# A change to a kernel

A Trainium2 kernel in raw Bass. Each change is traced through the code before it is run; then its result is given, and at the end why.

## The inputs

From the reference program:

~~~python
kernel_name = 'mk_early_fusion_d2_tok_img1024_r4_89ab06'
~~~

The reference program's inputs, by name, type and shape:

~~~text
x: float32 [8, 3, 256, 256]
txt: float32 [8, 128, 256]
L0_tok_scharr: float32 [2, 1, 3, 3]
L0_attn_W_Q: float32 [256, 256]
L0_attn_W_K: float32 [256, 256]
L0_attn_W_V: float32 [256, 256]
L0_attn_W_K_prime: float32 [256, 256]
L0_attn_W_O: float32 [256, 256]
L0_attn_alpha: float32 []
L0_ffn_w_gate: float32 [704, 256]
L0_ffn_w_up: float32 [704, 256]
L0_ffn_w_down: float32 [256, 704]
L1_attn_W_emb: float32 [2048, 256]
L1_attn_W_anchor: float32 [64, 64]
L1_attn_W_out: float32 [256, 1024]
L1_attn_b_out: float32 [256]
L1_ffn_w1s: float32 [256, 1024]
L1_ffn_w2s: float32 [256, 1024]
L1_ffn_w3s: float32 [1024, 256]
L1_ffn_W1: float32 [8, 256, 1024]
L1_ffn_W2: float32 [8, 256, 1024]
L1_ffn_W3: float32 [8, 1024, 256]
L1_ffn_Wg: float32 [256, 8]
~~~

## The kernel

This version passes the check below. Parts that the changes do not touch are left out, as marked.

~~~python
from contextlib import ExitStack
import concourse.bass as bass
from concourse import mybir
F32 = mybir.dt.float32
BF16 = mybir.dt.bfloat16
U32 = mybir.dt.uint32
I32 = mybir.dt.int32
ALU = mybir.AluOpType
ACT = mybir.ActivationFunctionType
AX = mybir.AxisListType
P = 128
B = 8
C = 256
KC = C // P
IMG = 256
TXT = 128
T = IMG + TXT
TT = T // P
# ... lines 19 to 22 left out
    def __init__(self, G, nc, name, per=0):
        self.sem = nc.alloc_semaphore(name=name)
        G["semaphores"].append(self.sem)
        self.per = per
    def at(self, i, n):
        return i * self.per + n
# ... lines 29 to 32 left out
def wait_all(eng, *waits):
    values = [eng.snap(eng.to_reg(signal.at(i, n))) for signal, i, n in waits]
    for (signal, _, _), value in zip(waits, values):
        eng.wait_ge(signal.sem, value)
# ... lines 37 to 46 left out
def constants(nc, ctx, G):
    G["ident"] = ctx.enter_context(nc.sbuf_tensor("ident", [P, P], F32))
    G["eps"] = ctx.enter_context(nc.sbuf_tensor("eps", [P, 1], F32))
    G["h"] = ctx.enter_context(nc.sbuf_tensor("h", [P, NT, C], F32))
    G["mv"] = ctx.enter_context(nc.sbuf_tensor("mv", [P, NT, 2], F32))
    G["rstd"] = ctx.enter_context(nc.sbuf_tensor("rstd", [P, NT], F32))
    G["bn"] = ctx.enter_context(nc.sbuf_tensor("bn", [P, NT, 6], F32))
# ... lines 54 to 65 left out
    step.did(dve.tensor_reduce(amax, src, AX.X, ALU.max, apply_absolute_value=True))
# ... lines 67 to 89 left out
def tokenize(nc, G, x, txt, scharr, wgate, wup, wdown, fp4_dram):
    ident, h, eps = G["ident"], G["h"], G["eps"]
    OFFS = (-1, 0, 1, 1 - P, P - 1)
    with ExitStack() as ctx:
        def sb(name, shape, dt=F32):
            return ctx.enter_context(nc.sbuf_tensor(name, shape, dt))
        def sig(name, per=0):
            return Signal(G, nc, name, per)
# ... lines 98 to 108 left out
        ps = ctx.enter_context(nc.psum_tensor("ps_tok", [P, 4, 512], F32))
# ... lines 110 to 118 left out
        with nc.Block() as block:
            @block.sync
            def _(sp):
# ... lines 122 to 126 left out
                for n, w in enumerate((wgate, wup)):
# ... lines 128 to 136 left out
                for n in range(2):
                    sp.wait_ge(wstep.sem, wstep.at(2 * n + 2, 0))
                    s = slice(n * W0 // 2, (n + 1) * W0 // 2)
# ... lines 140 to 144 left out
            def _(pool):
                pool.memset(ident[:], 0.0).then_inc(masks_done.sem, 1)
                pool.memset(masks[:], 0.0).then_inc(masks_done.sem, 1)
                pool.wait_ge(masks_done.sem, 2)
                pool.affine_select(ident[:], ident[:], [[-1, P]], ALU.not_equal, 1.0, base=0,
                                   channel_multiplier=1).then_inc(ident_done.sem, 1)
                for n, off in enumerate(OFFS):
                    pool.affine_select(masks[:, n], masks[:, n], [[-1, P]], ALU.not_equal, 1.0, base=-off,
                                       channel_multiplier=1).then_inc(masks_done.sem, 1)
                pool.wait_ge(ident_done.sem, 1)
            @block.vector
            def _(dve):
# ... lines 157 to 166 left out
                for f in range(2):
                    for kx in range(3):
# ... lines 169 to 171 left out
                        dve.tensor_scalar(main, masks[:, 0], tap(0), None, ALU.mult).then_inc(bands_done.sem, 1)
                        dve.tensor_scalar(band[:, f, kx, 1], masks[:, 3], tap(2), None, ALU.mult).then_inc(bands_done.sem, 1)
                        dve.tensor_scalar(band[:, f, kx, 2], masks[:, 4], tap(0), None, ALU.mult).then_inc(bands_done.sem, 1)
                        n += 3
                        for ky in (1, 2):
                            dve.wait_ge(bands_done.sem, n)
                            dve.scalar_tensor_tensor(main, masks[:, ky], tap(ky), main, ALU.mult, ALU.add
# ... lines 179 to 181 left out
                with dve.Fori(0, B // 2) as i:
                    for u in range(2):
# ... lines 184 to 186 left out
                        dve.tensor_scalar(g, pix[:, u, 0], GRAY[0], None, ALU.mult).then_inc(gray_step[u].sem, 1)
                        for ch in (1, 2):
                            dve.wait_ge(gray_step[u].sem, gray_step[u].at(i, ch))
                            dve.scalar_tensor_tensor(g, pix[:, u, ch], GRAY[ch], g, ALU.mult, ALU.add
# ... lines 191 to 204 left out
            def _(pe):
                pe.wait_ge(bands_done.sem, 30)
                with pe.Fori(0, B // 2) as i:
                    for u in range(2):
                        pe.wait_ge(gray_step[u].sem, gray_step[u].at(i, 3))
                        pe.wait_ge(mag_done[u].sem, mag_done[u].at(i, 0))
                        for f in range(2):
                            out = ps[:, 2 * u + f].rearrange("p (a c) -> p a c", a=2)
                            for kx in range(3):
                                g = gray[:, u, :, kx:kx + IMG]
                                pe.matmul(out, band[:, f, kx, 0], g, start=(kx == 0), stop=False)
                                pe.matmul(out[:, 0], band[:, f, kx, 1], g[:, 1], start=False, stop=False)
                                mm = pe.matmul(out[:, 1], band[:, f, kx, 2], g[:, 0], start=False, stop=(kx == 2))
                        mm.then_inc(edges_done[u].sem, 1)
            @block.scalar
            def _(act):
                with act.Fori(0, B // 2) as i:
                    for u in range(2):
                        act.wait_ge(edges_done[u].sem, edges_done[u].at(i, 1))
                        act.wait_ge(h_done[u].sem, h_done[u].at(i, 0))
                        for f in range(2):
                            act.activation(mag[:, u, f].rearrange("p a c -> p (a c)"), ps[:, 2 * u + f], ACT.Abs,
                                           scale=0.5).then_inc(mag_done[u].sem, 1)
# ... lines 228 to 242 left out
    def scalar(self, act):
        act.wait_ge(self.aggr_done.sem, NT)
        act.activation(self.G["rstd"][:], self.G["mv"][:, :, 1], ACT.Sqrt, bias=self.G["eps"][:]).then_inc(self.root_done.sem, 1)
# ... lines 246 to 253 stand in the diff
    scratch = nc.dram_tensor("parts_dram", [3, 3, C, T], BF16, kind="Internal").ap()
    WQ, WK, WKP, WV, WO = range(5)
    UNITS = H0 * KINDS
# ... lines 257 to 267 stand in the diff
             15: ("project", 3), 16: ("turn_outputs", 2), 17: ("project", 4), 18: ("project", 5),
# ... lines 269 to 278 stand in the diff
              "inputs": 2, "project": 2, None: None}[step]
        if step is None or not {-1: prev, 0: True, 1: more, 2: more2}[of]:
            return None, 0, 0
        return step, n, of
    with ExitStack() as ctx:
        def sb(name, shape, dt=F32):
            return ctx.enter_context(nc.sbuf_tensor(name, shape, dt))
        def sig(name, per=0):
            return Signal(G, nc, name, per)
        wT = sb("wT", [P, 5, KC, C])
        al = sb("al", [P, KINDS])
        xn = sb("xn", [P, TT, C])
        xT = sb("xT", [P, KC, T])
        parts = sb("parts", [P, 3, 3, KC, T], BF16)
        rest = sb("rest", [P, KC, T])
        qs = sb("qs", [P, 2, H0, T], BF16)
        ks = sb("ks", [P, 2, KINDS, H0, T], BF16)
# ... lines 296 to 301 stand in the diff
        y2 = sb("y2", [P, TT, QUAD, D0])
        y = sb("y", [P, TT, C])
        yT = sb("yT", [P, KC, T])
        ps = ctx.enter_context(nc.psum_tensor("ps_a0", [P, 8, 512], F32))
        psf = ps[:].rearrange("p a b -> p (a b)")
# ... lines 307 to 312 stand in the diff
                  .rearrange("p (a c) -> p a c", a=KC) for n in range(5)]
            @block.sync
            def _(sp):
                for n, w in enumerate((wq, wk, wkp, wv, wo)):
# ... lines 317 to 322 stand in the diff
                for n in range(5):
                    for k in range(KC):
                        for a in range(KC):
                            mm = pe.transpose(ps[:, n, k * C + a * P:k * C + (a + 1) * P],
                                              wn[n][:, a, k * P:(k + 1) * P], ident[:])
                    mm.then_inc(wTd.sem, 1)
            @block.scalar
            def _(act):
                for n in range(5):
                    act.wait_ge(wTd.sem, n + 1)
                    act.copy(wT[:, n].rearrange("p k c -> p (k c)"), ps[:, n]).then_inc(wTe.sem, 1)
                act.wait_ge(wTe.sem, 5)
                norm.scalar(act)
            @block.vector
            def _(dve):
                dve.wait_ge(alpha_in.sem, 16)
                dve.tensor_scalar(al[:, 1:2], al[:, 0:1], -1.0, 1.0, ALU.mult, ALU.add).then_inc(al_done.sem, 1)
                vf = vp[:].rearrange("p b t h e -> p (b t) h e")
                dve.memset(vf[:, :, :, D0:SLOT], 0.0).then_inc(vz.sem, 1)
                dve.wait_ge(vz.sem, 1)
                dve.memset(vf[:, :, :, D0:D0 + 1], 1.0).then_inc(vp_ready.sem, 1)
                norm.vector(dve)
                dve.memset(mx[:], 0.0).then_inc(vz.sem, 1)
                dve.wait_ge(vz.sem, 2)
                dve.wait_ge(vp_ready.sem, 1)
                dve.wait_ge(al_done.sem, 1)
        xn_done, xt_done, xT_done = sig("xn_done", TT), sig("xt_done", KC), sig("xT_done", KC)
# ... lines 350 to 359 stand in the diff
        yt_done, yT_done, op_done, h_done = sig("yt_done", KC), sig("yT_done", KC), sig("op_done", 2), sig("h_done0", 2)
        def for_images(eng, turn):
            turn(0, 0, False, True, True)
# ... lines 363 to 368 left out
        with nc.Block() as block:
            @block.sync
            def _(sp):
                def store_parts(i):
                    for m in range(3):
# ... lines 374 to 397 stand in the diff
                            sp.wait_ge(st_done.sem, st_done.at(i, 0))
                        stacks(i + 1, 1 - b, 1)
                        maxima(i + 1, 1 - b, 0)
                    if more2:
                        wait_all(sp, *((stack_in[1][m], i + 2, 0) for m in range(3)))
                        store_parts(i + 2)
                        wait_all(sp, (st_done, i, HALF))
# ... lines 405 to 410 stand in the diff
                for m in range(3):
                    sp.wait_ge(stack_in[1][m].sem, stack_in[1][m].at(1, 0))
                store_parts(1)
                stacks(1, 1, 0)
# ... lines 415 to 427 stand in the diff
                    pe.wait_ge(xn_done.sem, xn_done.at(i, TT))
                    for t in range(TT):
                        mm = pe.transpose(ps[:, bank, t * P:(t + 1) * P], xn[:, t, k * P:(k + 1) * P], ident[:])
                    mm.then_inc(xt_done.sem, 1)
                def project(i, n, bank=3):
# ... lines 433 to 435 left out
                    for k in range(KC):
                        mm = pe.matmul(ps[:, bank, 0:T], wT[:, m, k, a * P:(a + 1) * P], xT[:, k],
                                       start=(k == 0), stop=(k == KC - 1))
                    mm.then_inc(proj.sem, 1)
                def project_v(i, n, bank=3):
                    for t in range(2 * n, min(2 * n + 2, TT)):
                        for k in range(KC):
                            mm = pe.matmul(ps[:, bank, t % 2 * C:(t % 2 + 1) * C], xT[:, k, t * P:(t + 1) * P],
# ... lines 444 to 475 stand in the diff
                        pe.wait_ge(exp_done.sem, exp_done.at(i, QUAD * (g + 1)))
                        pe.wait_ge(o_done.sem, o_done.at(i, g))
                    for j in range(QUAD):
                        mm = pe.matmul(ps[j * SLOT:(j + 1) * SLOT, 7, 0:T],
                                       vp[:, b, t, g // 2 * QUAD + j], prob[:, g % 2, j, t],
                                       start=(t == 0), stop=(t == TT - 1), tile_position=(0, j * SLOT))
                    if t == TT - 1:
                        mm.then_inc(av_done.sem, 1)
                def turn_outputs(i, g):
                    pe.wait_ge(o_done.sem, o_done.at(i, g + 1))
                    for t in range(TT):
                        mm = pe.transpose(ps[:, 3, t * P:(t + 1) * P], osb[:, g % 2, t * P:(t + 1) * P], ident[:])
                    mm.then_inc(oT_done.sem, 1)
                def turn_y(i, k):
                    pe.wait_ge(y_done.sem, y_done.at(i, GROUPS))
                    for t in range(TT):
                        mm = pe.transpose(ps[:, 3, t * P:(t + 1) * P], y[:, t, k * P:(k + 1) * P], ident[:])
# ... lines 493 to 500 left out
                STEPS = {"turn_outputs": (turn_outputs, y_done), "values": (project_v, v_done),
                         "turn_y": (turn_y, yT_done), "inputs": (turn_inputs, xT_done),
                         "project": (project, parts_done), "output": (output, h_done)}
                def in_bank3(step, i, n, last):
                    if last:
                        signal, image, count = last
                        pe.wait_ge(signal.sem, signal.at(image, count))
                    do, signal = STEPS[step]
                    do(i, n)
                    return signal, i, n + 1
                def turn(i, b, prev, more, more2):
                    last = (y_done, i - 1, GROUPS - 2) if prev else (parts_done, 1, 3 * KC)
# ... lines 513 to 524 stand in the diff
                freed = []
                for e, (step, n) in enumerate(PREPARE + [("values", 0), ("values", 1)]):
                    if e >= 4:
                        signal, count = freed[e - 4]
                        pe.wait_ge(signal.sem, signal.at(0, count))
                    do, signal = STEPS[step]
                    do(0, n, 4 + e % 4)
                    freed.append((signal, n + 1))
                pe.wait_ge(v_done.sem, v_done.at(0, 2))
                last = None
# ... lines 535 to 541 stand in the diff
                last = in_bank3("turn_outputs", i, GROUPS - 2, last)
                for t in range(TT):
                    values(i, 1, GROUPS - 1, t)
                last = in_bank3("turn_outputs", i, GROUPS - 1, last)
# ... lines 546 to 550 left out
            def _(act):
                def copy_inputs(i, k, bank=3):
                    act.wait_ge(xt_done.sem, xt_done.at(i, k + 1))
                    act.copy(xT[:, k], ps[:, bank, 0:T]).then_inc(xT_done.sem, 1)
                def high_part(i, n, bank=3):
# ... lines 556 to 558 left out
                    act.mul(parts[:, n // KC, 0, n % KC], ps[:, bank, 0:T],
                            float(D0) ** -0.5 if n < KC else 1.0).then_inc(hi_done.sem, 1)
                def copy_v(i, b, n, bank=3):
                    act.wait_ge(pv_done.sem, pv_done.at(i, n + 1))
                    t = min(2, TT - 2 * n)
                    act.copy(vp[:, b, 2 * n:2 * n + t, :, 0:D0],
                             ps[:, bank, 0:t * C].rearrange("p (t h d) -> p t h d", t=t, h=H0)).then_inc(v_done.sem, 1)
                def copy_outputs(i, g):
# ... lines 567 to 569 left out
                    act.copy(osb[:, g % 2], ps[:, 7, 0:T]).then_inc(o_done.sem, 1)
                def copy_y(i, k):
                    act.wait_ge(yt_done.sem, yt_done.at(i, k + 1))
                    act.copy(yT[:, k], ps[:, 3, 0:T]).then_inc(yT_done.sem, 1)
                def turn(i, b, prev, more, more2):
                    for v in range(UNITS):
                        g, j = v // QUAD, v % QUAD
# ... lines 577 to 579 left out
                        act.activation(prob[:, g % 2, j], ps[:, 4:7, 0:T], ACT.Exp).then_inc(exp_done.sem, 1)
                        if j == QUAD - 1 and g:
                            copy_outputs(i, g - 1)
                        if v == QUAD - 1 and prev:
                            copy_outputs(i - 1, GROUPS - 1)
                        step, n, of = bank3(v, prev, more, more2)
# ... lines 586 to 606 left out
            def _(dve):
                def inputs(i):
                    if not isinstance(i, int) or i:
                        dve.wait_ge(xt_done.sem, xt_done.at(i, 0))
                    for t in range(TT):
                        n = i * TT + t
                        dve.tensor_scalar(xn[:, t], h[:, n], mv[:, n, 0:1], rstd[:, bass.ds(n, 1)],
                                          ALU.subtract, ALU.mult).then_inc(xn_done.sem, 1)
                def low_parts(i, n, bank=3):
                    m, a = n // KC, n % KC
                    scale = float(D0) ** -0.5 if m == 0 else 1.0
# ... lines 618 to 620 left out
                    dve.scalar_tensor_tensor(rest[:, a], ps[:, bank, 0:T], scale, parts[:, m, 0, a],
                                             ALU.mult, ALU.subtract).then_inc(part_step.sem, 1)
                    dve.wait_ge(part_step.sem, part_step.at(i, 2 * n + 1))
                    dve.tensor_copy(parts[:, m, 1, a], rest[:, a]).then_inc(part_step.sem, 1)
                    dve.wait_ge(part_step.sem, part_step.at(i, 2 * n + 2))
# ... lines 626 to 645 stand in the diff
                    n = 5 * q + 2 * kp
                    o = ps[:, 3, 0:T].rearrange("p (t j e) -> p t j e", t=TT, j=QUAD)
                    to = y[:, :, q * QUAD * D0:(q + 1) * QUAD * D0].rearrange("p t (j d) -> p t j d", j=QUAD)
                    dve.wait_ge(oT_done.sem, oT_done.at(i, g + 1))
# ... lines 650 to 652 left out
                    dve.reciprocal(rec[:], o[:, :, :, D0]).then_inc(y_step.sem, 1)
                    dve.wait_ge(y_step.sem, y_step.at(i, n + 1))
                    dve.tensor_scalar(rec[:], rec[:], al[:, kp:kp + 1], None, ALU.mult).then_inc(y_step.sem, 1)
                    dve.wait_ge(y_step.sem, y_step.at(i, n + 2))
                    over = rec[:].unsqueeze(3).to_broadcast([P, TT, QUAD, D0])
                    if kp == 0:
                        dve.tensor_tensor(to, o[:, :, :, 0:D0], over, ALU.mult).then_inc(y_done.sem, 1)
                    else:
                        dve.tensor_tensor(y2[:], o[:, :, :, 0:D0], over, ALU.mult).then_inc(y_step.sem, 1)
                        dve.wait_ge(y_step.sem, y_step.at(i, n + 3))
                        dve.tensor_tensor(to, to, y2[:], ALU.add).then_inc(y_done.sem, 1)
# ... lines 664 to 669 left out
                def turn(i, b, prev, more, more2):
                    if more2:
                        inputs(i + 2)
                    for v in range(UNITS):
                        if more:
                            ring(i + 1, ring_part(v))
                        step, n, of = bank3(v, prev, more, more2)
# ... lines 677 to 686 left out
                for step, n, entries in first_ring():
                    if step == "project":
                        low_parts(1, n)
                    ring(0, entries)
# ... lines 691 to 695 left out
def ffn0(nc, G, fp4_dram):
    h, mv, rstd, ident = G["h"], G["mv"], G["rstd"], G["ident"]
    with ExitStack() as ctx:
        def sb(name, shape, dt=F32):
            return ctx.enter_context(nc.sbuf_tensor(name, shape, dt))
        def sig(name, per=0):
            return Signal(G, nc, name, per)
        wguT = sb("wguT", [P, 2, KC, PAD0])
        wdT = sb("wdT", [P, IT0, C])
        ps = ctx.enter_context(nc.psum_tensor("ps_f0", [P, 8, 512], F32))
        psf = ps[:].rearrange("p a b -> p (a b)")
        with ExitStack() as own:
            def sb1(name, shape, dt=F32):
                return own.enter_context(nc.sbuf_tensor(name, shape, dt))
# ... lines 710 to 722 left out
            with nc.Block() as block:
                @block.sync
                def _(sp):
                    for n in range(3):
                        s = slice(n * NGU, (n + 1) * NGU)
                        sp.dma_start(wn[:, s], fp4_dram[:, s]).then_inc(w_in[n].sem, 16)
                @block.vector
                def _(dve):
                    norm.vector(dve)
                @block.tensor
                def _(pe):
                    for n, (at, _) in enumerate(moves):
                        bank = n // 4
                        if n % (len(moves) // 3) == 0:
                            pe.wait_ge(w_in[n // (len(moves) // 3)].sem, 16)
                        if n % 4 == 0 and bank >= 8:
                            pe.wait_ge(copied.sem, bank - 7)
                        mm = pe.transpose(ps[:, bank % 8, n % 4 * P:(n % 4 + 1) * P], wn[:, at:at + P], ident[:])
                        if n % 4 == 3:
                            mm.then_inc(turned.sem, 1)
                @block.scalar
                def _(act):
                    n = 0
                    for flat, count in out_flat:
                        for k in range(0, count, 4):
                            act.wait_ge(turned.sem, n + 1)
                            act.copy(flat[:, k * P:(k + 4) * P], ps[:, n % 8]).then_inc(copied.sem, 1)
                            n += 1
                    act.wait_ge(copied.sem, n)
                    norm.scalar(act)
# ... lines 753 to 781 left out
        with nc.Block() as block:
            @block.vector
            def _(dve):
                def spread(x, n):
                    return x.unsqueeze(2).to_broadcast([P, n, BLOCK])
                def quantize(step, src, q, s, n):
                    step.did(dve.tensor_reduce(s[:, 0], src, AX.X, ALU.max, apply_absolute_value=True))
                    step.settle()
                    step.did(dve.scalar_tensor_tensor(s[:, 1], s[:, 0], 1.0 / 6.0, tiny[:, 0:n], ALU.mult, ALU.max))
# ... lines 791 to 805 left out
                def hidden(i, t):
                    for s in range(2):
                        u = 2 * t + s
                        dve.wait_ge(silu_done.sem, silu_done.at(i, u + 1))
                        dve.tensor_tensor(hid[:, t % 2, s * HALF0:(s + 1) * HALF0], gate[:, u % 2], ps[:, 2 * (u % 2) + 1, 0:HALF0],
                                          ALU.mult).then_inc(hid_done.sem, 1)
# ... lines 812 to 838 left out
            def _(pool):
# ... lines 840 to 869 left out
            def _(pe):
# ... lines 871 to 916 left out
            def _(act):
# ... lines 918 to 966 left out
def attention1(nc, G, wemb, wanc, wout, bout, E, w1s, w2s, w3s, W1, W2, W3):
    h, mv, rstd, ident, bn = G["h"], G["mv"], G["rstd"], G["ident"], G["bn"]
    with ExitStack() as ctx:
        def sb(name, shape, dt=F32):
            return ctx.enter_context(nc.sbuf_tensor(name, shape, dt))
        def sig(name, per=0):
            return Signal(G, nc, name, per)
# ... lines 974 to 978 left out
        ps = ctx.enter_context(nc.psum_tensor("ps_a1", [P, 8, 512], F32))
# ... lines 980 to 983 left out
        def half(n):
# ... lines 985 to 987 left out
        with ExitStack() as own:
            def sb1(name, shape, dt=F32):
                return own.enter_context(nc.sbuf_tensor(name, shape, dt))
# ... lines 991 to 1006 left out
            with nc.Block() as block:
                @block.sync
                def _(sp):
                    for n in range(2):
                        sp.dma_start(an2[:, n], wanc).then_inc(an_in.sem, 16)
                    sp.dma_start(we[:], wemb.rearrange("(a p) c -> p a c", p=P)).then_inc(w_in.sem, 16)
                    sp.dma_start(wo_[:], wout.rearrange("(a p) c -> p a c", p=P)).then_inc(w_in.sem, 16)
                    sp.dma_start(bo[:], bout.partition_broadcast(P)).then_inc(bo_in.sem, 16)
                    sp.wait_ge(bo_in.sem, 16)
                @block.vector
                def _(dve):
                    dve.memset(bd[:], 0.0).then_inc(bd_zero.sem, 1)
                    dve.wait_ge(bd_zero.sem, 1)
                    dve.wait_ge(an_t.sem, 1)
                    for a in range(2):
                        for n in range(2):
                            dve.tensor_copy(bd[half(n), a, half(swapped(a, n))], ps[half(n), 7, 0:A1]).then_inc(bd_done.sem, 1)
                    norm.vector(dve)
                    for k in range(KC):
                        dve.wait_ge(sc_done.sem, k + 1)
                        dve.tensor_scalar(wsT[:, k], psf[:, k * ANCH:(k + 1) * ANCH], float(D1) ** -0.5, None, ALU.mult
                                          ).then_inc(sc_copied.sem, 1)
                    dve.wait_ge(sc_copied.sem, KC)
                @block.tensor
                def _(pe):
                    pe.wait_ge(an_in.sem, 32)
                    pe.transpose(ps[:, 7, 0:A1], an2[:].rearrange("p n d -> p (n d)"), ident[0:A1, 0:A1]).then_inc(an_t.sem, 1)
                    pe.wait_ge(w_in.sem, 32)
                    pe.wait_ge(bd_done.sem, 4)
                    for k in range(KC):
                        for a in range(PAIRS):
                            mm = pe.matmul(psf[:, k * ANCH + a * P:k * ANCH + (a + 1) * P], we[:, a, k * P:(k + 1) * P],
                                           bd[:, a % 2], start=True, stop=True)
                        mm.then_inc(sc_done.sem, 1)
                    for n, src in enumerate(moves):
                        bank = n // 4
                        if n % 4 == 0 and bank >= 4:
                            pe.wait_ge(copied.sem, bank - 3)
                        mm = pe.transpose(ps[:, 4 + bank % 4, n % 4 * P:(n % 4 + 1) * P], src, ident[:])
                        if n % 4 == 3:
                            mm.then_inc(turned.sem, 1)
                @block.scalar
                def _(act):
                    n = 0
                    for flat, count in outs:
                        for k in range(count):
                            act.wait_ge(turned.sem, n + 1)
                            act.copy(flat[:, k * 512:(k + 1) * 512], ps[:, 4 + n % 4]).then_inc(copied.sem, 1)
                            n += 1
                    act.wait_ge(copied.sem, n)
                    norm.scalar(act)
# ... lines 1058 to 1084 left out
        with nc.Block() as block:
            @block.sync
            def _(sp):
                for b, (w1, w2, w3_) in enumerate(((w1s, w2s, w3s), (W1[0], W2[0], W3[0]), (W1[1], W2[1], W3[1]))):
                    for m, w in enumerate((w1, w2)):
                        sp.dma_start(E["w12"][:, b, m], w.rearrange("(k p) n -> p k n", p=P)).then_inc(expert_w_in.sem, 16)
                    sp.dma_start(E["w3"][:, b], w3_.rearrange("(a p) n -> p a n", p=P)).then_inc(expert_w_in.sem, 16)
                sp.wait_ge(empty_done.sem, 2)
                sp.dma_start(E["xs"].rearrange("(t p) c -> p t c", p=P),
                             E["empty"][:, 0:C].unsqueeze(1).to_broadcast([P, SLOTS1 + 2, C])).then_inc(empty_in.sem, 16)
                sp.dma_start(E["hs"].rearrange("(t p) c -> p t c", p=P),
                             E["empty"][:].unsqueeze(1).to_broadcast([P, SLOTS1 + 1, C + 1])).then_inc(empty_in.sem, 16)
                sp.wait_ge(expert_w_in.sem, 16 * 9)
                sp.wait_ge(empty_in.sem, 32)
            @block.vector
            def _(dve):
                def inputs(i, b):
                    for t in range(TT):
                        n = i * TT + t
                        dve.tensor_scalar(xn[:, b, t], h[:, n], mv[:, n, 0:1], rstd[:, bass.ds(n, 1)],
                                          ALU.subtract, ALU.mult).then_inc(xn_done.sem, 1)
                def less_max(i, t):
                    x = psf[:, 0:ANCH].rearrange("p (h a) -> p h a", a=A1)
                    dve.wait_ge(lg_done.sem, lg_done.at(i, t + 1))
                    dve.tensor_reduce(gmax[:, t % 2], x, AX.X, ALU.max).then_inc(gmax_done.sem, 1)
# ... lines 1110 to 1120 left out
                def turn(i, b, more):
# ... lines 1122 to 1137 left out
                    dve.scalar_tensor_tensor(cs[:, 3], cs[:, 0], TINY, cs[:, 2], ALU.is_ge, ALU.mult).then_inc(cs_done.sem, 1)
# ... lines 1139 to 1162 left out
            def _(pool):
# ... lines 1164 to 1172 left out
                def turn(i, b, more):
                    pool.wait_ge(xn_done.sem, xn_done.at(i, TT))
                    pool.tensor_tensor(h[:, bass.ds(i * TT, TT)], h[:, bass.ds(i * TT, TT)],
                                       bo[:].unsqueeze(1).to_broadcast([P, TT, C]), ALU.add).then_inc(bias_done.sem, 1)
# ... lines 1177 to 1179 left out
                pool.memset(E["empty"][:, C:C + 1].bitcast(U32), NT * P).then_inc(empty_done.sem, 1)
# ... lines 1181 to 1183 left out
            def _(pe):
# ... lines 1185 to 1206 left out
                def turn(i, b, more):
# ... lines 1208 to 1223 left out
                    for a in range(PAIRS):
                        for k in range(KC):
                            for n in range(2):
                                of = a * P + swapped(a, n) * A1
                                mm = pe.matmul(ps[half(n), 2, a * A1:(a + 1) * A1], wvT[:, k, a * P + n * D1:a * P + (n + 1) * D1],
                                               yT[:, k, of:of + A1], start=(k == 0), stop=(k == KC - 1),
                                               tile_position=(0, n * D1))
# ... lines 1231 to 1237 left out
                    for a in range(PAIRS):
                        for n in range(2):
                            m = swapped(a, n)
                            mm = pe.matmul(g_bank(a)[half(m)], oT[half(n), a], woT[half(n), a], start=True, stop=True,
                                           tile_position=(n * D1, m * D1))
# ... lines 1243 to 1261 left out
            def _(act):
                def copy_inputs(i):
                    for k in range(KC):
                        act.wait_ge(xt_done.sem, xt_done.at(i, k + 1))
                        act.copy(xT[:, k], ps[:, 2 + k, 0:T]).then_inc(xT_done.sem, 1)
# ... lines 1267 to 1305 left out
def expert_buffers(nc, ctx):
    return {"w12": ctx.enter_context(nc.sbuf_tensor("w12", [P, 3, 2, KC, INTER1], F32)),
            "w3": ctx.enter_context(nc.sbuf_tensor("w3", [P, 3, IT1, C], F32)),
            "empty": ctx.enter_context(nc.sbuf_tensor("empty_row", [P, C + 1], F32)),
            "xs": nc.dram_tensor("grouped_x", [(SLOTS1 + 2) * P, C], F32, kind="Internal").ap(),
            "hs": nc.dram_tensor("grouped_h", [(SLOTS1 + 1) * P, C + 1], F32, kind="Internal").ap()}
def experts(nc, G, E, W1, W2, W3, Wg, out):
    h, mv, rstd, ident = G["h"], G["mv"], G["rstd"], G["ident"]
    w12, w3, xs_dram, hs_dram = E["w12"], E["w3"], E["xs"], E["hs"]
    rows = out.rearrange("b t c -> (b t) c")
    def buffer(e):
        return (e + 1) % 3
    with ExitStack() as ctx:
        def sb(name, shape, dt=F32):
            return ctx.enter_context(nc.sbuf_tensor(name, shape, dt))
        def sig(name, per=0):
            return Signal(G, nc, "e_" + name, per)
        ps = ctx.enter_context(nc.psum_tensor("ps_e", [P, 8, 512], F32))
# ... lines 1324 to 1331 left out
        ones = sb("ones", [P, P])
# ... lines 1333 to 1371 left out
        with nc.Block() as block:
            @block.sync
            def _(sp):
# ... lines 1375 to 1393 left out
            def _(pool):
                pool.memset(wg[:], 0.0).then_inc(wg_zero.sem, 1)
                pool.memset(ones[:], 1.0).then_inc(const_done.sem, 1)
# ... lines 1397 to 1436 left out
            def _(pe):
# ... lines 1438 to 1527 left out
            def _(act):
                def copy_inputs(i):
                    act.wait_ge(xt_done.sem, xt_done.at(i, 1))
                    act.copy(xT_all[:, i], ps[:, 6:8, 0:T]).then_inc(xT_done.sem, 1)
                def gelu(i, a):
                    act.wait_ge(gu_done.sem, gu_done.at(i, a + 1))
                    act.wait_ge(hid_done.sem, hid_done.at(i, a - 1) if a >= 2 else hid_done.at(i, 0))
                    act.activation(gel[:, a % 2], ps[:, 2 * (a % 2), 0:T], ACT.Gelu).then_inc(gelu_done.sem, 1)
# ... lines 1536 to 1546 left out
                for g in range(B // LANES):
                    act.wait_ge(lgt_done.sem, g + 1)
                    act.copy(lgT[:, g], ps[:, g, 0:T]).then_inc(lgT_done.sem, 1)
# ... lines 1550 to 1566 left out
            def _(dve):
                def inputs(i):
                    for t in range(TT):
                        n = i * TT + t
                        dve.tensor_scalar(xall[:, n], h[:, n], mv[:, n, 0:1], rstd[:, n:n + 1],
                                          ALU.subtract, ALU.mult).then_inc(xn_done.sem, 1)
# ... lines 1573 to 1660 left out
                with dve.Fori(0, total) as s:
                    dve.wait_ge(o_done.sem, o_done.at(s, 0))
                    for n in range(HALVES):
# ... lines 1664 to 1666 left out
                        dve.tensor_tensor(hid_r[:, n * 4:(n + 1) * 4].rearrange("p a t -> p (a t)"), gel_r[:, n], ps[:, 2 * n + 1],
                                          ALU.mult).then_inc(rhid_done.sem, 1)
# ... lines 1669 to 1672 left out
                    dve.tensor_copy(row_id[:], hp[:, C:C + 1].bitcast(U32)).then_inc(id_done.sem, 1)
def early_fusion(nc, x, txt, scharr, wq, wk, wv, wkp, wo, alpha, wgate, wup, wdown, wemb, wanc, wout, bout,
                 w1s, w2s, w3s, W1, W2, W3, Wg, out):
    with ExitStack() as ctx:
        G = {"semaphores": []}
# ... lines 1678 to 1715 left out
~~~

## The check

Each version is built for the chip and then run in the instruction-level simulator with its race detector on. The run must end, and the outputs must be finite and agree with the reference within bounds. A version can fail by a data race, a semaphore race, a deadlock, NaN or inf, wrong values, a read of memory that it has not written, or a refusal by the build. The simulator fills memory that was never written with NaN and refuses most reads of bytes that still belong to an earlier tile.

## Change 1, to the kernel above

~~~diff
--- before.py
+++ after.py
@@ -246,8 +246,10 @@
 H0, D0 = 16, C // 16
 QUAD = 4
 SLOT = 2 * D0
-SLOTS = ((0, 0), (1, 0), (2, 0), (0, 1), (1, 1), (0, 2))
-NS = len(SLOTS) * D0
+MAIN = ((0, 0), (1, 0), (0, 1))
+MINOR = ((2, 0), (1, 1), (0, 2))
+NS = len(MAIN) * D0
+UPPER = P // 2
 KINDS = 2
 def attention0(nc, G, wq, wk, wv, wkp, wo, alpha):
     h, mv, rstd, ident = G["h"], G["mv"], G["rstd"], G["ident"]
@@ -257,11 +259,27 @@
     GROUPS = UNITS // QUAD
     HALF = UNITS // 2
     NM = HALF * TT
-    RING = [(u, t) for u in range(HALF) for t in range(TT)] + [(0, None)] \
-        + [(u, t) for u in range(HALF, UNITS) for t in range(TT)] + [(1, None)]
-    NR = len(RING)
+    RING = [(q, kp, t) for q in range(QUAD) for kp in range(KINDS) for t in range(TT)] + [None]
+    NI = 2 * len(RING)
+    NT2 = 2 * len(RING) - 1
+    NR = 2 * NT2
     def ring_part(v):
-        return range(NR * v // UNITS, NR * (v + 1) // UNITS)
+        return list(range(NI * v // UNITS, NI * (v + 1) // UNITS))
+    def ring_item(e):
+        half, n = divmod(e, len(RING))
+        return half, n, half * NT2 + 2 * n
+    def side_of(hh):
+        return hh // QUAD % 2
+    def main_rows(side):
+        return slice(side * UPPER, side * UPPER + NS)
+    def slot_rows(side):
+        for s in range(len(MAIN)):
+            yield MAIN[s], side * UPPER + s * D0
+            yield MINOR[s], (1 - side) * UPPER + s * D0
+    def shift_row(side, kp, k):
+        return side * UPPER + NS + 2 * kp + k
+    def all_rows(side):
+        return slice(0, UPPER + NS + 4 * side)
     BANK3 = {0: ("turn_outputs", 6), 3: ("values", 0), 4: ("turn_outputs", 7), 5: ("values", 1),
              6: ("turn_y", 0), 7: ("turn_y", 1), 8: ("turn_outputs", 0), 9: ("inputs", 0), 10: ("inputs", 1),
              11: ("project", 0), 12: ("turn_outputs", 1), 13: ("project", 1), 14: ("project", 2),
@@ -269,10 +287,10 @@
              19: ("output", 0), 20: ("turn_outputs", 3), 21: ("output", 1), 24: ("turn_outputs", 4),
              28: ("turn_outputs", 5)}
     PREPARE = [("inputs", n) for n in range(KC)] + [("project", n) for n in range(3 * KC)]
-    EARLY = 3
+    EARLY = 2
     def first_ring():
         for e, (step, n) in enumerate(PREPARE):
-            yield step, n, range(e * EARLY, NR if e == len(PREPARE) - 1 else (e + 1) * EARLY)
+            yield step, n, range(e * EARLY, NI if e == len(PREPARE) - 1 else (e + 1) * EARLY)
     def bank3(v, prev, more, more2):
         step, n = BANK3.get(v, (None, 0))
         of = {"turn_outputs": -1 if n >= GROUPS - 2 else 0, "values": 1, "turn_y": -1, "output": -1,
@@ -296,6 +314,7 @@
         vp = sb("vp", [P, 2, TT, H0, SLOT])
         mx = sb("mx", [P, 3, KINDS, H0 // 2, TT])
         mneg = sb("mneg", [P, 2, 2, P], BF16)
+        ones = sb("kind_rows", [4, KINDS, T], BF16)
         prob = sb("prob", [P, 2, QUAD, TT, T])
         osb = sb("osb", [P, 2, T])
         rec = sb("rec", [P, TT, QUAD])
@@ -307,6 +326,7 @@
         w_in, alpha_in = sig("w0_in"), sig("alpha_in")
         wTd, wTe = sig("w0_turned"), sig("w0_copied")
         al_done, vp_ready, ks_ready, vz = sig("al_done"), sig("vp_ready"), sig("ks_ready"), sig("vz")
+        rows_zero, ones_made = sig("rows_zero"), sig("ones_made")
         norm = LayerNorm(nc, G, "ln_attn0")
         with nc.Block() as block:
             wn = [prob[:].rearrange("p a b c d -> p (a b c d)")[:, n * KC * C:(n + 1) * KC * C]
@@ -317,6 +337,18 @@
                     sp.dma_start(wn[n], w.rearrange("(a p) c -> p a c", p=P)).then_inc(w_in.sem, 16)
                 sp.dma_start(al[:, 0:1], alpha.rearrange("(a b) -> a b", b=1).partition_broadcast(P)
                              .rearrange("p a b -> p (a b)")).then_inc(alpha_in.sem, 16)
+            @block.gpsimd
+            def _(pool):
+                for kp in range(KINDS):
+                    pool.memset(ones[0:4, kp], float(kp)).then_inc(ones_made.sem, 1)
+                pool.wait_ge(ones_made.sem, 2)
+                for kp in range(KINDS):
+                    pool.memset(ones[0:2, kp], 1.0 - kp).then_inc(ones_made.sem, 1)
+                for stack in (qs[UPPER // 2:UPPER].rearrange("p b h t -> p (b h t)"),
+                              ks[UPPER // 2:UPPER].rearrange("p b k h t -> p (b k h t)")):
+                    pool.memset(stack.bitcast(U32), 0).then_inc(rows_zero.sem, 1)
+                pool.wait_ge(ones_made.sem, 4)
+                pool.wait_ge(rows_zero.sem, 2)
             @block.tensor
             def _(pe):
                 pe.wait_ge(w_in.sem, 80)
@@ -350,10 +382,10 @@
         proj, hi_done, part_step = sig("proj", 3 * KC), sig("hi_done", 3 * KC), sig("part_step", 6 * KC)
         parts_done, pv_done, v_done = sig("parts_done", 3 * KC), sig("pv_done", 2), sig("v_done", 2)
         scr_out = [sig(f"scr_out{m}", 16) for m in range(3)]
-        stack_in = [[sig(f"stack_in{n}{m}", 16 * len(SLOTS)) for m in range(3)] for n in range(2)]
+        stack_in = [[sig(f"stack_in{n}{m}", 16 * 4 * len(MAIN)) for m in range(3)] for n in range(2)]
         ring_full, ring_free = sig("ring_full", NR), sig("ring_free", NR)
         mneg_step, mneg_done = sig("mneg_step", 2), sig("mneg_done", 2)
-        mrow_in = [sig(f"mrow_in{n}", 64) for n in range(2)]
+        mrow_in = [sig(f"mrow_in{n}", 128) for n in range(2)]
         st_done, exp_done = sig("st_done", UNITS), sig("exp_done", UNITS)
         av_done, o_done, oT_done = sig("av_done", GROUPS), sig("o_done", GROUPS), sig("oT_done", GROUPS)
         y_step, y_done = sig("y_step", 5 * GROUPS // 2), sig("y_done", GROUPS)
@@ -374,24 +406,28 @@
                         sp.wait_ge(parts_done.sem, parts_done.at(i, KC * (m + 1)))
                         sp.dma_start(scratch[m].rearrange("k (a p) t -> p k a t", p=P), parts[:, m]
                                      ).then_inc(scr_out[m].sem, 16)
+                def quad(half, side):
+                    return slice((2 * half + side) * QUAD, (2 * half + side + 1) * QUAD)
                 def stacks(i, b, half):
-                    heads = slice(half * H0 // 2, (half + 1) * H0 // 2)
                     for m in range(3):
                         sp.wait_ge(scr_out[m].sem, scr_out[m].at(i, 16))
-                        for s, pair in enumerate(SLOTS):
-                            k = pair[0] if m == 0 else pair[1]
-                            to = qs[s * D0:(s + 1) * D0, b, heads] if m == 0 else ks[s * D0:(s + 1) * D0, b, m - 1, heads]
-                            sp.dma_start(to, scratch[m, k].rearrange("(h d) t -> d h t", d=D0)[:, heads]
-                                         ).then_inc(stack_in[half][m].sem, 16)
+                        for side in range(2):
+                            heads = quad(half, side)
+                            for pair, r in slot_rows(side):
+                                k = pair[0] if m == 0 else pair[1]
+                                to = qs[r:r + D0, b, heads] if m == 0 else ks[r:r + D0, b, m - 1, heads]
+                                sp.dma_start(to, scratch[m, k].rearrange("(h d) t -> d h t", d=D0)[:, heads]
+                                             ).then_inc(stack_in[half][m].sem, 16)
                 def maxima(i, b, half):
                     sp.wait_ge(mneg_done.sem, mneg_done.at(i, half + 1))
+                    n = QUAD * TT
                     for kp in range(KINDS):
-                        for k in range(2):
-                            r = NS + 2 * kp + k
-                            n = NM // KINDS
-                            sp.dma_start(qs[r:r + 1, b, half * H0 // 2:(half + 1) * H0 // 2]
-                                         .rearrange("o h (a q) -> o (h a) q", q=P),
-                                         mneg[kp * n:(kp + 1) * n, half, k]).then_inc(mrow_in[half].sem, 16)
+                        for side in range(2):
+                            for k in range(2):
+                                r = shift_row(side, kp, k)
+                                sp.dma_start(qs[r:r + 1, b, quad(half, side)].rearrange("o h (a q) -> o (h a) q", q=P),
+                                             mneg[(2 * kp + side) * n:(2 * kp + side + 1) * n, half, k]
+                                             ).then_inc(mrow_in[half].sem, 16)
                 def turn(i, b, prev, more, more2):
                     if more:
                         if prev:
@@ -405,6 +441,13 @@
                         stacks(i + 2, b, 0)
                     if more:
                         maxima(i + 1, 1 - b, 1)
+                for b in range(2):
+                    for kp in range(KINDS):
+                        for half in range(2):
+                            for side in range(2):
+                                r = shift_row(side, 0, 0)
+                                sp.dma_start(ks[r:r + 4, b, kp, quad(half, side)],
+                                             ones[:, kp].unsqueeze(1).to_broadcast([4, QUAD, T])).then_inc(ks_ready.sem, 16)
                 store_parts(0)
                 for half in range(2):
                     stacks(0, 0, half)
@@ -415,13 +458,6 @@
                 for half in range(2):
                     maxima(0, 0, half)
                 for_images(sp, turn)
-            @block.gpsimd
-            def _(pool):
-                for kp in range(KINDS):
-                    pool.memset(ks[NS:NS + 4, :, kp], float(kp)).then_inc(ks_ready.sem, 1)
-                pool.wait_ge(ks_ready.sem, 2)
-                for kp in range(KINDS):
-                    pool.memset(ks[NS:NS + 2, :, kp], 1.0 - kp).then_inc(ks_ready.sem, 1)
             @block.tensor
             def _(pe):
                 def turn_inputs(i, k, bank=3):
@@ -444,32 +480,36 @@
                                            wT[:, WV, k], start=(k == 0), stop=(k == KC - 1))
                     mm.then_inc(pv_done.sem, 1)
                 def ring(i, b, entries):
-                    for r in entries:
-                        u, t = RING[r]
-                        if r in (0, NR // 2):
+                    for e in entries:
+                        half, n, r = ring_item(e)
+                        if n == 0:
                             for m in range(3):
-                                signal = stack_in[r // (NR // 2)][m]
-                                pe.wait_ge(signal.sem, signal.at(i, 16 * len(SLOTS)))
-                        back = 3 if t is not None else 1
-                        if r >= back:
-                            pe.wait_ge(ring_free.sem, ring_free.at(i, r - back + 1))
+                                signal = stack_in[half][m]
+                                pe.wait_ge(signal.sem, signal.at(i, signal.per))
+                        if RING[n] is None:
+                            pe.wait_ge(ring_free.sem, ring_free.at(i, r))
+                            pe.transpose(ps[0:2 * NM, r % 3, 0:P], mx[:, half:half + 2].rearrange("p n k h t -> p (n k h t)"),
+                                         ident[:]).then_inc(ring_full.sem, 1)
+                            continue
+                        if r:
+                            pe.wait_ge(ring_free.sem, ring_free.at(i, r - 1))
                         elif not isinstance(i, int) or i:
                             pe.wait_ge(ring_free.sem, ring_free.at(i, 0))
-                        if t is None:
-                            mm = pe.transpose(ps[0:2 * NM, r % 3, 0:P], mx[:, u:u + 2].rearrange("p n k h t -> p (n k h t)"),
-                                              ident[:])
-                        else:
-                            mm = pe.matmul(ps[:, r % 3, 0:T], qs[0:NS, b, u // 2, t * P:(t + 1) * P],
-                                           ks[0:NS, b, u % 2, u // 2], start=True, stop=True)
-                        mm.then_inc(ring_full.sem, 1)
+                        q, kp, t = RING[n]
+                        for side in range(2):
+                            hh, rows = (2 * half + side) * QUAD + q, main_rows(side)
+                            pe.matmul(ps[:, (r + side) % 3, 0:T], qs[rows, b, hh, t * P:(t + 1) * P],
+                                      ks[rows, b, kp, hh], start=True, stop=True, tile_position=(side * UPPER, 0)
+                                      ).then_inc(ring_full.sem, 1)
                 def scores(i, b, v):
                     hh, kp = v // (2 * QUAD) * QUAD + v % QUAD, v // QUAD % 2
+                    rows = all_rows(side_of(hh))
                     if v % HALF == 0:
                         pe.wait_ge(mrow_in[v // HALF].sem, mrow_in[v // HALF].at(i, 64))
                     pe.wait_ge(exp_done.sem, exp_done.at(i, v))
                     for t in range(TT):
-                        mm = pe.matmul(ps[:, 4 + t, 0:T], ks[0:NS + 4, b, kp, hh, t * P:(t + 1) * P],
-                                       qs[0:NS + 4, b, hh], start=True, stop=True)
+                        mm = pe.matmul(ps[:, 4 + t, 0:T], ks[rows, b, kp, hh, t * P:(t + 1) * P],
+                                       qs[rows, b, hh], start=True, stop=True)
                     mm.then_inc(st_done.sem, 1)
                 def values(i, b, g, t):
                     if t == 0:
@@ -513,12 +553,14 @@
                     for v in range(UNITS):
                         g, j = v // QUAD, v % QUAD
                         scores(i, b, v)
+                        if more:
+                            ring(i + 1, 1 - b, ring_part(v)[:1])
                         if j and g:
                             values(i, b, g - 1, j - 1)
                         elif j and prev:
                             values(i - 1, 1 - b, GROUPS - 1, j - 1)
                         if more:
-                            ring(i + 1, 1 - b, ring_part(v))
+                            ring(i + 1, 1 - b, ring_part(v)[1:])
                         step, n, of = bank3(v, prev, more, more2)
                         if step:
                             last = in_bank3(step, i + of, n, last)
@@ -535,7 +577,7 @@
                 for step, n, entries in first_ring():
                     last = in_bank3(step, 1, n, last)
                     ring(0, 0, entries)
-                pe.wait_ge(ks_ready.sem, 4)
+                pe.wait_ge(ks_ready.sem, 256)
                 for_images(pe, turn)
                 i = B - 1
                 last = (y_done, i, GROUPS - 2)
@@ -626,20 +668,22 @@
                     dve.tensor_tensor(parts[:, m, 2, a], rest[:, a], parts[:, m, 1, a], ALU.subtract
                                       ).then_inc(parts_done.sem, 1)
                 def ring(i, entries):
-                    for r in entries:
-                        u, t = RING[r]
-                        dve.wait_ge(ring_full.sem, ring_full.at(i, r + 1))
-                        if t is not None:
-                            hh = u // 2
-                            at = mx[:, hh // (H0 // 2), u % 2, hh % (H0 // 2), t:t + 1]
-                            dve.tensor_reduce(at, ps[:, r % 3, 0:T], AX.X, ALU.max).then_inc(ring_free.sem, 1)
+                    for e in entries:
+                        half, n, r = ring_item(e)
+                        if RING[n] is not None:
+                            q, kp, t = RING[n]
+                            for side in range(2):
+                                dve.wait_ge(ring_full.sem, ring_full.at(i, r + side + 1))
+                                dve.tensor_reduce(mx[:, half, kp, side * QUAD + q, t:t + 1], ps[:, (r + side) % 3, 0:T],
+                                                  AX.X, ALU.max).then_inc(ring_free.sem, 1)
                         else:
-                            dve.tensor_scalar(mneg[0:NM, u, 0], ps[0:NM, r % 3, 0:P], -1.0, None, ALU.mult
+                            dve.wait_ge(ring_full.sem, ring_full.at(i, r + 1))
+                            dve.tensor_scalar(mneg[0:NM, half, 0], ps[0:NM, r % 3, 0:P], -1.0, None, ALU.mult
                                               ).then_inc(mneg_step.sem, 1)
-                            dve.wait_ge(mneg_step.sem, mneg_step.at(i, u + 1))
-                            dve.scalar_tensor_tensor(mneg[0:NM, u, 1], ps[0:NM, r % 3, 0:P], -1.0, mneg[0:NM, u, 0],
+                            dve.wait_ge(mneg_step.sem, mneg_step.at(i, half + 1))
+                            dve.scalar_tensor_tensor(mneg[0:NM, half, 1], ps[0:NM, r % 3, 0:P], -1.0, mneg[0:NM, half, 0],
                                                      ALU.mult, ALU.subtract).then_inc(mneg_done.sem, 1)
-                            dve.wait_ge(mneg_done.sem, mneg_done.at(i, u + 1))
+                            dve.wait_ge(mneg_done.sem, mneg_done.at(i, half + 1))
                             dve.sem_inc(ring_free.sem, 1)
                 def normalize(i, g):
                     q, kp = g // 2, g % 2
~~~

### Trace

1. The hunks, in order.
- Constants: `SLOTS` becomes `MAIN` and `MINOR`; `NS` falls from 96 to 48; `UPPER` = 64.
- Ring: 25 items per half, `NI` = 50, `NT2` = 49, `NR` = 98. Row helpers are added.
- `EARLY` becomes 2, and `first_ring` ends at `NI`.
- New SBUF tensor `ones` ("kind_rows") and semaphores `rows_zero`, `ones_made`.
- A Pool body in the first block sets `ones` and zeroes partitions 32 to 63 of `qs` and `ks`.
- Periods: `stack_in` becomes 192, `mrow_in` becomes 128.
- Sync: `stacks` and `maxima` are split by side. New DMAs fill the `ks` shift rows. The old Pool block is removed.
- Tensor: `ring` issues pairs of row-tiled matmuls over banks 0 to 2. `scores` uses `all_rows`. The ring is split around `values`, and the `ks_ready` wait becomes 256.
- Vector: `ring` reduces pairs and indexes `mneg` by half.

2. Ring counts. `RING` has 4*2*3 = 24 triples plus None, so 25. Signals per half are 24*2 + 1 = 49. Over two halves that is 98 = `NR`, the period of both ring semaphores. `ring_item(24)` gives (0, 24, 48); `ring_item(25)` gives (1, 0, 49); `ring_item(49)` gives (1, 24, 97). The counts agree on both engines.

3. Can a pair overwrite a bank that is not yet reduced? At r = 2 the banks are 2 and 0. Bank 0 was last written by signal 0, and `ring_free.at(i, r - 1)` asks for 1 free. At r = 49 the banks are 1 and 2, last used by signals 46 and 47, while 48 frees are asked. At r = 0 of a later image `at(i, 0)` asks for every earlier free. The transpose at r = 48 waits for 48 frees, hence for every `mx` write of the half. The bank order holds.

4. Do the two concurrent row tiles collide? Side 0 uses partitions 0 to 47 with `tile_position=(0, 0)`, and side 1 uses 64 to 111 with (64, 0). They write different banks, `(r + side) % 3`. The Trainium skill page on PSUM forbids different row tiles in one bank at once. A reuse of a bank by the other side comes two signals later and passes a `ring_free` wait, which closes it.

5. Vector side. `mx[:, half, kp, side * QUAD + q, t]` covers head positions 0 to 7. The transpose of half 0 reads `mx[:, 0:2]`, which includes half 1. Half-1 reductions wait on `ring_full` of matmuls that stand after the transpose, and PE matmuls complete in program order, so the read comes first. The transposed rows are (n, kp, h, t): 2*24 = 48 = `NM` rows for the wanted half. `maxima` takes `(2 * kp + side) * 12`, which fits h = side*4 + q.

6. Row coverage in `scores`. Side 0 reads 0 to 111: main 0-47, shift 48-51, zeros 52-63, minor 64-111. Side 1 reads 0 to 115: minor 0-47, zeros 48-63, main 64-111, shift 112-115. Rows 32 to 47 of the memset are overwritten by stacks. The memset stands in the earlier block, which ends with `pool.wait_ge(rows_zero.sem, 2)`. Every row has a writer. `side_of(hh)` gives 0, 1, 0, 1 over quads, matching `quad(half, side)`.

7. `ones`. After the first memsets kp 0 holds zeros and kp 1 holds ones. The next pair puts 1 and 0 in rows 0 and 1 after a wait of 2. So kind 0 has (1,1,0,0) and kind 1 has (0,0,1,1). This matches `shift_row` = base + 2*kp + k. The Pool waits for 4 before the block ends. There are 2*2*2*2 = 16 DMAs, giving 256, and `pe.wait_ge(ks_ready.sem, 256)` asks for all of them. Ring matmuls do not touch shift rows. Growth is 2*384*2 = 1536 bytes per partition, plus no change in `qs` or `ks`.

8. `stack_in`. Per half and m: 2 sides times 6 rows blocks = 12 DMAs = 192. The period is 16*4*3 = 192, and the ring waits for `signal.per`. Full count, sound.

9. `mrow_in`. The loops in `maxima` are kp (2), side (2), k (2): 8 DMAs, each `.then_inc(mrow_in[half].sem, 16)`, so 128 per image and half. The new period is 128. Does the reader ask for 128? The line in `scores` stays `pe.wait_ge(mrow_in[v // HALF].sem, mrow_in[v // HALF].at(i, 64))`. For image 0 it asks for 64, for image 1 for 192, for image 7 for 960; the full values are 128, 256 and 1024. Each wait is half a round short.

10. Does another line close the gap? At image 0, v = 0 the tensor engine has passed `ks_ready` 256, whose DMAs are issued before `maxima(0, 0, 0)`, and then `exp_done.at(0, 0)` = 0. Neither covers the maxima. The printed sync lines put no wait between the eight DMAs. So kp 1's four DMAs (rows 50, 51, 114, 115) may be in flight when the matmul reads `qs[rows, b, hh]` over rows 0 to 111. Rows 50 and 51 are among them.

11. Which increments meet the value 64? The Trainium skill page on DMA says that each DMA's completion comes as separate engine increments and that completion is not FIFO per issuing engine. With eight DMAs in flight on one semaphore, 64 can be made of parts of any of them. Even the first four need not have landed. That is a wait that different increments can meet, and it also leaves the `qs` read unordered with the writes. The wait stands ahead of the read.

12. Remaining places. `ring_part(v)` always has one or two entries (50/32), so `[:1]` is never empty, and the order of items is kept. `first_ring` has 8 entries: 0-1 up to 12-13, then 14 to 49. Both engines use the same list. No wait exceeds what is posted, so no deadlock arises from the counts.

13. Weighing. The one fault is the stale 64 in `scores` against 128 posted. It is met at the first `scores` of image 0 and in every later round. Two labels fit: the wait is ambiguous among eight unordered DMAs, and the read of the shift rows is unordered. The ambiguous wait comes first, so a semaphore race is the forecast, with a data race on `qs` as the close second.

Verdict before the run: it fails with a semaphore race (chance of passing: 3 in 100).

### Result

The version failed with a semaphore race.

~~~text
SemaphoreRace: PE (I-1519) waits for semaphore $136 mrow_in0 >= 64, which can be met by SP (I-681) (incremented it to 16), SP (I-682) (incremented it to 32), SP (I-683) (incremented it to 48), SP (I-684) (incremented it to 64) and also by SP (I-685) (incremented it to 80), SP (I-686) (incremented it to 96), SP (I-687) (incremented it to 112), SP (I-688) (incremented it to 128): on hardware the wait may pass after either.
~~~

## Trying a fix

Steps 9 and 11 found this fault: `scores` still asks `mrow_in[v // HALF].at(i, 64)`. The message's `mrow_in0 >= 64` is that wait at image 0, and SP (I-681) to (I-688) are the eight `maxima` DMAs, which reach 128. Only the full period of 128 covers all eight.

~~~diff
--- before.py
+++ after.py
@@ -506,5 +506,5 @@
                     rows = all_rows(side_of(hh))
                     if v % HALF == 0:
-                        pe.wait_ge(mrow_in[v // HALF].sem, mrow_in[v // HALF].at(i, 64))
+                        pe.wait_ge(mrow_in[v // HALF].sem, mrow_in[v // HALF].at(i, 128))
                     pe.wait_ge(exp_done.sem, exp_done.at(i, v))
                     for t in range(TT):
~~~

Each wait now needs all eight DMAs of its image and half, so it is met one way and orders every shift row before the read. The next image's `maxima` needs `mneg_done` from a ring that follows this wait, so no later increment can fill the count. Exactly 128 are posted per round, hence no deadlock. The remaining risk is a hidden fault in the new row layout or paired ring. Chance of passing: 87 in 100.

The patched version passed the check.

The pass confirms that a wait for 128 clears the reported race and that the paired ring and new rows raise no second fault in the check; the patched version was not run on a chip. It cures the fault: the read now follows the whole round of DMAs. It gives up no part of the change. The wait also covers the four DMAs of side 1, whose bytes the first eight units of the half do not read, but a count on the one shared semaphore cannot tell them from the four of side 0. The printed lines show no other place to mend.

## Why change 1 failed

The deciding rule comes from the Trainium skill page on DMA: DMAs in flight on one semaphore complete in no fixed order, and partial completions of later ones can fill a count, so only the full total shows that all have landed. Before the change four DMAs made 64 that total. A chip could be harmed too: the matmul may read shift rows still being written, likely giving wrong shifts (not run).

The trace in hindsight. The forecast was right, and by the true cause. Steps 9 to 11 decided it, and they hold. One false step: step 4 says a reuse of a bank by the other side "comes two signals later". Signal 0 uses bank 0 on side 0 and signal 3 uses bank 0 on side 1, so it is three; the `ring_free` wait still covers it. The pass of the patched version bears out, as far as the check goes, the bank order, row coverage and counts of steps 2 to 8 and 12. The unordered `qs` read of step 10 has the same cause, and the patched version does not have it.

To carry over. When a change alters how many DMAs post to one semaphore per round, recount the posts and compare them with the period and with the count in every wait; a wait left below the new total can be met part-way, by increments of any of the DMAs in flight.
